# First version of a five-engine, hand-synchronised kernel for LayerNorm, masked linear attention, FiLM and the output projection

A Trainium2 kernel in raw Bass, reviewed for correctness before it was run.

## The reference

~~~python
import numpy as np
import jax
import jax.numpy as jnp
def _softmax(x, axis=-1):
    return jax.nn.softmax(x, axis=axis)
def _gelu(x):
    return jax.nn.gelu(x, approximate=True)
def _silu(x):
    return jax.nn.silu(x)
def _sigmoid(x):
    return jax.nn.sigmoid(x)
def _layernorm(x, axis=-1, eps=1e-05):
    m = jnp.mean(x, axis=axis, keepdims=True)
    v = jnp.var(x, axis=axis, keepdims=True)
    return (x - m) / jnp.sqrt(v + eps)
def _scatter_add(tgt, idx, src, axis=0):
    return tgt.at[idx].add(src)
def _segment_sum(src, seg, n):
    return jax.ops.segment_sum(src, seg, n)
kernel_name = 'mk_cond_seq_d1_seqx_r4_234aa5'
def setup_inputs(seed: int=0):
    np.random.seed(seed)
    _w = jnp.asarray
    def _rec_inputs():
        import jax
        import jax.numpy as jnp
        _rk = jax.random.key(seed)
        x = -0.0003929 + 0.9999 * jax.random.normal(jax.random.fold_in(_rk, 1), (32, 64, 256), jnp.float32)
        _lenS = 64 - jax.random.randint(jax.random.fold_in(_rk, 7), (32,), 0, max(1, 64 // 4) + 1, jnp.int32)
        _lenS2 = 64 - jax.random.randint(jax.random.fold_in(_rk, 8), (32,), 0, max(1, 64 // 4) + 1, jnp.int32)
        cond_2048 = 0.00782532 + 1.00527 * jax.random.normal(jax.random.fold_in(_rk, 11), (32, 512), jnp.float32)
        _validS = jnp.arange(64)[None, :] < _lenS[:, None]
        _validS2 = jnp.arange(64)[None, :] < _lenS2[:, None]
        _causal = jnp.tril(jnp.ones((64, 64), dtype=bool))
        mask_BxS_ik0 = jnp.where(jnp.broadcast_to(_validS[:, :], (32, 64)), 0, 1).astype(jnp.int32)
        return (x, cond_2048, mask_BxS_ik0)
    x, cond_2048, mask_BxS_ik0 = _rec_inputs()
    def _L0_cond_setup():
        import jax, jax.numpy as jnp
        import numpy as np
        H = 16
        LN_EPS = 1e-05
        def _layernorm(x, scale, bias):
            mu = jnp.mean(x, axis=-1, keepdims=True)
            var = jnp.var(x, axis=-1, keepdims=True)
            return (x - mu) * jax.lax.rsqrt(var + LN_EPS) * scale + bias
        key = jax.random.key(seed)
        ks = jax.random.split(key, 8)
        B, T, D, E = (4, 1024, 256, 512)
        s = 0.02
        return {'x': jax.random.normal(ks[0], (B, T, D), jnp.float32), 'emb': jax.random.normal(ks[1], (B, E), jnp.float32), 'src_mask': jax.random.randint(ks[2], (B, T), 0, 2).astype(jnp.int32), 'norm_scale': jnp.ones((D,), jnp.float32), 'norm_bias': jnp.zeros((D,), jnp.float32), 'Wq': jax.random.normal(ks[3], (D, D), jnp.float32) * s, 'bq': jnp.zeros((D,), jnp.float32), 'Wk': jax.random.normal(ks[4], (D, D), jnp.float32) * s, 'bk': jnp.zeros((D,), jnp.float32), 'Wv': jax.random.normal(ks[5], (D, D), jnp.float32) * s, 'bv': jnp.zeros((D,), jnp.float32), 'film_emb_W': jax.random.normal(ks[6], (E, 2 * D), jnp.float32) * s, 'film_emb_b': jnp.zeros((2 * D,), jnp.float32), 'film_norm_scale': jnp.ones((D,), jnp.float32), 'film_norm_bias': jnp.zeros((D,), jnp.float32), 'film_out_W': jax.random.normal(ks[7], (D, D), jnp.float32) * s, 'film_out_b': jnp.zeros((D,), jnp.float32)}
    _L0_cond_all = _L0_cond_setup()
    _L0_cond_in = {k: v for k, v in _L0_cond_all.items() if k in ('norm_scale', 'norm_bias', 'Wq', 'bq', 'Wk', 'bk', 'Wv', 'bv', 'film_emb_W', 'film_emb_b', 'film_norm_scale', 'film_norm_bias', 'film_out_W', 'film_out_b')}
    del _L0_cond_all
    return {'x': x, 'cond_2048': cond_2048, 'mask_BxS_ik0': mask_BxS_ik0, 'L0_cond_norm_scale': _L0_cond_in['norm_scale'], 'L0_cond_norm_bias': _L0_cond_in['norm_bias'], 'L0_cond_Wq': _L0_cond_in['Wq'], 'L0_cond_bq': _L0_cond_in['bq'], 'L0_cond_Wk': _L0_cond_in['Wk'], 'L0_cond_bk': _L0_cond_in['bk'], 'L0_cond_Wv': _L0_cond_in['Wv'], 'L0_cond_bv': _L0_cond_in['bv'], 'L0_cond_film_emb_W': _L0_cond_in['film_emb_W'], 'L0_cond_film_emb_b': _L0_cond_in['film_emb_b'], 'L0_cond_film_norm_scale': _L0_cond_in['film_norm_scale'], 'L0_cond_film_norm_bias': _L0_cond_in['film_norm_bias'], 'L0_cond_film_out_W': _L0_cond_in['film_out_W'], 'L0_cond_film_out_b': _L0_cond_in['film_out_b']}
def reference(x, cond_2048, mask_BxS_ik0, L0_cond_norm_scale, L0_cond_norm_bias, L0_cond_Wq, L0_cond_bq, L0_cond_Wk, L0_cond_bk, L0_cond_Wv, L0_cond_bv, L0_cond_film_emb_W, L0_cond_film_emb_b, L0_cond_film_norm_scale, L0_cond_film_norm_bias, L0_cond_film_out_W, L0_cond_film_out_b):
    import jax
    import jax.numpy as jnp
    def _L0_cond_ref(x, emb, src_mask, norm_scale, norm_bias, Wq, bq, Wk, bk, Wv, bv, film_emb_W, film_emb_b, film_norm_scale, film_norm_bias, film_out_W, film_out_b):
        import jax, jax.numpy as jnp
        import numpy as np
        H = 16
        LN_EPS = 1e-05
        def _layernorm(x, scale, bias):
            mu = jnp.mean(x, axis=-1, keepdims=True)
            var = jnp.var(x, axis=-1, keepdims=True)
            return (x - mu) * jax.lax.rsqrt(var + LN_EPS) * scale + bias
        B, T, D = x.shape
        dh = D // H
        xn = _layernorm(x, norm_scale, norm_bias)
        q = xn @ Wq + bq
        k = xn @ Wk + bk
        v = xn @ Wv + bv
        mask = (src_mask == 1)[:, :, None]
        k = jnp.where(mask, -jnp.inf, k)
        v = jnp.where(mask, 0.0, v)
        q = q.reshape(B, T, H, dh).transpose(0, 2, 1, 3)
        k = k.reshape(B, T, H, dh).transpose(0, 2, 1, 3)
        v = v.reshape(B, T, H, dh).transpose(0, 2, 1, 3)
        q = jax.nn.softmax(q, axis=-1)
        k = jax.nn.softmax(k, axis=2)
        attn = jnp.einsum('bhse,bhsd->bhed', k, v)
        y = jnp.einsum('bhtd,bhed->bhte', q, attn)
        y = y.transpose(0, 2, 1, 3).reshape(B, T, D)
        emb_out = jax.nn.silu(emb) @ film_emb_W + film_emb_b
        scale, shift = jnp.split(emb_out, 2, axis=-1)
        h = _layernorm(y, film_norm_scale, film_norm_bias) * (1.0 + scale[:, None, :]) + shift[:, None, :]
        h = jax.nn.silu(h) @ film_out_W + film_out_b
        return x + h
    x = _L0_cond_ref(x, cond_2048, mask_BxS_ik0, L0_cond_norm_scale, L0_cond_norm_bias, L0_cond_Wq, L0_cond_bq, L0_cond_Wk, L0_cond_bk, L0_cond_Wv, L0_cond_bv, L0_cond_film_emb_W, L0_cond_film_emb_b, L0_cond_film_norm_scale, L0_cond_film_norm_bias, L0_cond_film_out_W, L0_cond_film_out_b)
    return x
_drawn_inputs = setup_inputs
def setup_inputs(seed=0):
    import zlib
    import numpy as np
    out = dict(_drawn_inputs(seed))
    spreads = {'L0_cond_norm_scale': (1.0, 0.6),
     'L0_cond_norm_bias': (0.0, 0.1),
     'L0_cond_bq': (0.0, 0.336),
     'L0_cond_bk': (0.0, 0.8),
     'L0_cond_bv': (0.0, 0.1),
     'L0_cond_film_emb_b': (0.0, 0.279),
     'L0_cond_film_norm_scale': (1.0, 0.2),
     'L0_cond_film_norm_bias': (0.0, 0.43),
     'L0_cond_film_out_b': (0.0, 0.1)}
    factors = {}
    for name, (base, spread) in spreads.items():
        noise = np.random.default_rng([zlib.crc32(name.encode()), seed]).standard_normal(out[name].shape)
        drawn = base * np.exp(spread * noise) if base else spread * noise
        out[name] = jnp.asarray(drawn.astype(out[name].dtype))
    for name, factor in factors.items():
        out[name] = (out[name] * factor).astype(out[name].dtype)
    return out
~~~

## The kernel

A first version; none has passed the check yet.

The kernel runs the whole layer as a software pipeline over eight units of 256 tokens. Each engine walks eleven steps: four unrolled, one trip of a two-step loop, then five unrolled. Projections use float32r matmuls on high and low parts, with norm scale folded into the weights and biases and mask added through extra contraction rows. Attention becomes block-diagonal 128-wide matmuls, SiLU is computed through tanh so that one activation table suffices, and explicit semaphores order all five engines over double-buffered SBUF and eight PSUM banks.

~~~python
from contextlib import ExitStack
import concourse.bass as bass
from concourse import mybir
F32 = mybir.dt.float32
F32R = mybir.dt.float32r
I32 = mybir.dt.int32
ALU = mybir.AluOpType
ACT = mybir.ActivationFunctionType
X = mybir.AxisListType.X
P = 128
EPS = 1e-5
MASKED = -1e30
MASKED_EXP = -3e38
class Unit:
    def __init__(self, pair, side):
        self.pair, self.side = pair, side
    def back(self, n):
        return Unit(self.pair + (self.side - n) // 2, (self.side - n) % 2)
    def times(self, n, plus=0):
        return self.pair * (2 * n) + (self.side * n + plus)
    def within(self, units):
        return not isinstance(self.pair, int) or 0 <= self.times(1) < units
def wait(engine, semaphore, value):
    if not isinstance(value, int) or value > 0:
        engine.wait_ge(semaphore, value)
def build(nc, x, cond, mask, norm_scale, norm_bias, wq, bq, wk, bk, wv, bv, film_w, film_b,
          film_scale, film_bias, out_w, out_b, consts, out):
    B, T, D = x.shape
    E = cond.shape[1]
    HEAD = 16
    H = D // HEAD
    KD = D // P
    KE = E // P
    TILES = 2
    UT = TILES * P
    UNITS = B * T // UT
    UB = UT // T
    TB = P // T
    PAIR = 2 * HEAD
    G = P // PAIR
    V0, K0, O0 = D, 2 * D, 3 * D
    ROWS = PAIR + 1
    STEPS = UNITS + 3
    LOOP = (4, UNITS - 2)
    assert KD == 2 and UB == 4 and P % T == 0 and H * HEAD == D
    x_u = x.rearrange("b t d -> (b t) d").rearrange("(u j p) d -> p u j d", j=TILES, p=P)
    out_u = out.rearrange("b t d -> (b t) d").rearrange("(u j p) d -> p u j d", j=TILES, p=P)
    with ExitStack() as ctx:
        def sb(name, shape, dt=F32):
            return ctx.enter_context(nc.sbuf_tensor(name, shape, dt))
        def sem(name):
            return ctx.enter_context(nc.semaphore(name))
        def bank(name):
            return ctx.enter_context(nc.psum_tensor(name, [P, 512], F32))
        const = sb("const", [P, P + PAIR + P // HEAD])
        ident = const[:, 0:P]
        head_mask = const[:, P:P + PAIR]
        head_ones = const[:, P + PAIR:P + PAIR + P // HEAD]
        w_raw = sb("w_raw", [P, KD, 4 * D])
        w_hi = sb("w_hi", [P, KD, 4 * D], F32R)
        w_lo = sb("w_lo", [P, KD, 4 * D], F32R)
        w_full = sb("w_full", [P, KD, 4 * D])
        VECS = 6 * KD
        vec_rows = sb("vec_rows", [VECS, P])
        cols = sb("cols", [P, VECS])
        n_scale, n_bias, f_scale, f_bias = (cols[:, i * KD:(i + 1) * KD] for i in range(4))
        emb_b = cols[:, 4 * KD:6 * KD]
        emb_b1 = sb("emb_b1", [P, 2 * KD])
        nb_wide = sb("nb_wide", [P, KD, ROWS])
        b_raw = sb("b_raw", [ROWS, 4 * D])
        b_full = sb("b_full", [ROWS, 4 * D])
        b_rows = sb("b_rows", [ROWS, 4 * D], F32R)
        one_rows = sb("one_rows", [ROWS, P], F32R)
        kt_rows = sb("kt_rows", [65, D], F32R)
        tok_rows = sb("tok_rows", [65, B * T], F32R)
        mask_raw = sb("mask_raw", [65, B * T], I32)
        film_raw = sb("film_raw", [P, KE, 2 * D])
        cond_s = sb("cond_s", [B, E])
        cond_t = sb("cond_t", [B, E])
        cond_silu = sb("cond_silu", [B, E])
        condT = sb("condT", [P, KE, B])
        film_1 = sb("film_1", [P, KD, B])
        film_2 = sb("film_2", [P, KD, B])
        film_g = sb("film_g", [P, KD, B])
        film_s = sb("film_s", [P, KD, B])
        power = sb("power", [P, TILES])
        def two(name, shape, dt=F32):
            return [sb(f"{name}{i}", shape, dt) for i in range(2)]
        xa = two("xa", [P, TILES, D])
        xr = two("xr", [P, TILES, D])
        bn = two("bn", [P, TILES, 6])
        mv = two("mv", [P, TILES, 2])
        var_e = two("var_e", [P, TILES])
        neg_mu = two("neg_mu", [P, TILES])
        rstd = two("rstd", [P, TILES])
        shift = two("shift", [P, TILES])
        z = two("z", [P, TILES, D])
        z_hi = two("z_hi", [P, KD, UT], F32R)
        z_lo = two("z_lo", [P, KD, UT], F32R)
        k_max = two("k_max", [P, KD * UB])
        k_sum = two("k_sum", [P, KD * UB])
        k_rec = two("k_rec", [P, KD * UB])
        k_exp = two("k_exp", [P, KD, UT])
        k_soft = two("k_soft", [P, KD, UT])
        q_max = two("q_max", [P, TILES, H])
        q_sub = two("q_sub", [P, TILES, D])
        q_exp = two("q_exp", [P, TILES, D])
        v = two("v", [P, TILES, D])
        qk_t = two("qk_t", [P, TILES, 2, KD, P])
        a_diag = two("a_diag", [P, TB, TILES, KD, P])
        q_rec = two("q_rec", [P, TILES, H])
        y = two("y", [P, TILES, D])
        bn2 = two("bn2", [P, TILES, 6])
        mv2 = two("mv2", [P, TILES, 2])
        var_e2 = two("var_e2", [P, TILES])
        neg_mu2 = two("neg_mu2", [P, TILES])
        rstd2 = two("rstd2", [P, TILES])
        shift2 = two("shift2", [P, TILES])
        yn = two("yn", [P, TILES, D])
        hp = two("hp", [P, KD, UT])
        th = two("th", [P, KD, UT])
        h2 = two("h2", [P, KD, UT])
        h_hi = two("h_hi", [P, KD, UT], F32R)
        h_lo = two("h_lo", [P, KD, UT], F32R)
        res = two("res", [P, TILES, D])
        ps_z, ps_k, ps_qv0, ps_qv1, ps_t0, ps_t1, ps_a, ps_y = [bank(f"ps{i}") for i in range(8)]
        ps_qv = [ps_qv0, ps_qv1]
        ps_t = [ps_t0, ps_t1]
        ps_h = ps_t
        ps_o = ps_y
        A_COLS = TILES * KD * PAIR
        a_bank = [ps_a, ps_y]
        den_ps = ps_a[:, 256:256 + TILES * H].rearrange("p (j h) -> p j h", j=TILES)
        s_vec, s_vecps = sem("s_vec"), sem("s_vecps")
        s_const, s_cols, s_wk, s_w, s_brow, s_wo, s_mask, s_cond, s_film = map(
            sem, ["s_const", "s_cols", "s_wk", "s_w", "s_brow", "s_wo", "s_mask", "s_cond", "s_film"])
        s_zeros, s_power, s_full, s_split, s_nbw, s_brps, s_bfull, s_brdy, s_krows, s_maskrow = map(
            sem, ["s_zeros", "s_power", "s_full", "s_split", "s_nbw", "s_brps", "s_bfull", "s_brdy",
                  "s_krows", "s_maskrow"])
        s_ctanh, s_csilu, s_ctps, s_ct, s_fps, s_f1, s_filmdone = map(
            sem, ["s_ctanh", "s_csilu", "s_ctps", "s_ct", "s_fps", "s_f1", "s_filmdone"])
        x_in = [sem("x_in0"), sem("x_in1")]
        r_in = [sem("r_in0"), sem("r_in1")]
        stored = [sem("stored0"), sem("stored1")]
        bn_done, aggr_done, stats_x, rstd_x, shift_x, z_done = map(
            sem, ["bn_done", "aggr_done", "stats_x", "rstd_x", "shift_x", "z_done"])
        zt_full, zhi_done, zlo_done = map(sem, ["zt_full", "zhi_done", "zlo_done"])
        kt_full, kmax_done, kexp_done, krec_done, ksoft_done = map(
            sem, ["kt_full", "kmax_done", "kexp_done", "krec_done", "ksoft_done"])
        qv_full, qmax_done, qsub_done, qexp_done, v_done = map(
            sem, ["qv_full", "qmax_done", "qsub_done", "qexp_done", "v_done"])
        t_full, t_read = map(sem, ["t_full", "t_read"])
        a_full, a_read = map(sem, ["a_full", "a_read"])
        y_full, qrec_done, y_read = map(sem, ["y_full", "qrec_done", "y_read"])
        bn2_done, aggr2_done, stats_y, rstd_y, shift_y, yn_done = map(
            sem, ["bn2_done", "aggr2_done", "stats_y", "rstd_y", "shift_y", "yn_done"])
        h_full, film_act, film_dve, tanh_done, silu_done, hhi_done, hlo_done = map(
            sem, ["h_full", "film_act", "film_dve", "tanh_done", "silu_done", "hhi_done", "hlo_done"])
        o_full, res_done = map(sem, ["o_full", "res_done"])
        block = ctx.enter_context(nc.Block())
        def steps(engine, step):
            for s in range(LOOP[0]):
                step(Unit(s // 2, s % 2))
            with engine.Fori(LOOP[0] // 2, LOOP[1] // 2) as pair:
                step(Unit(pair, 0))
                step(Unit(pair, 1))
            for s in range(LOOP[1], STEPS):
                step(Unit(s // 2, s % 2))
        @block.sync
        def _(sp):
            def load_x(u):
                if u.within(UNITS):
                    wait(sp, z_done, u.times(TILES, -TILES))
                    sp.dma_start(xa[u.side][:], x_u[:, u.times(1)]).then_inc(x_in[u.side], 16)
            load_x(Unit(0, 0))
            for i, (vec, n) in enumerate(((norm_scale, KD), (norm_bias, KD), (film_scale, KD), (film_bias, KD),
                                          (film_b, 2 * KD))):
                sp.dma_start(vec_rows[i * KD:i * KD + n, :], vec.rearrange("(k p) -> k p", p=P)).then_inc(s_vec, 16)
            sp.dma_start(w_raw[:, :, K0:K0 + D], wk.rearrange("(k p) n -> p k n", p=P)).then_inc(s_wk, 16)
            sp.dma_start(mask_raw[64:65, :], mask.rearrange("(a b) t -> a (b t)", a=1)).then_inc(s_mask, 16)
            sp.dma_start(w_raw[:, :, 0:D], wq.rearrange("(k p) n -> p k n", p=P)).then_inc(s_w, 16)
            sp.dma_start(w_raw[:, :, V0:V0 + D], wv.rearrange("(k p) n -> p k n", p=P)).then_inc(s_w, 16)
            load_x(Unit(0, 1))
            for i, w in enumerate((bq, bv, bk, out_b)):
                sp.dma_start(b_raw[:, i * D:(i + 1) * D],
                             w.rearrange("(a n) -> a n", a=1).to_broadcast([ROWS, D])
                             ).then_inc(s_brow, 16)
            sp.dma_start(cond_s[:], cond).then_inc(s_cond, 16)
            sp.dma_start(film_raw[:], film_w.rearrange("(k p) n -> p k n", p=P)).then_inc(s_film, 16)
            sp.dma_start(w_raw[:, :, O0:O0 + D], out_w.rearrange("(k p) n -> p k n", p=P)).then_inc(s_wo, 16)
            def step(s):
                load_x(s.back(-2))
                u = s.back(2)
                if u.within(UNITS):
                    wait(sp, res_done, u.times(1, -1))
                    sp.dma_start(xr[u.side][:], x_u[:, u.times(1)]).then_inc(r_in[u.side], 16)
                u = s.back(3)
                if u.within(UNITS):
                    wait(sp, res_done, u.times(1, 1))
                    sp.dma_start(out_u[:, u.times(1)], res[u.side][:]).then_inc(stored[u.side], 16)
            steps(sp, step)
            for side in range(2):
                sp.wait_ge(stored[side], 16 * UNITS // 2)
        @block.gpsimd
        def _(pool):
            nc.gpsimd.memset(power[:], -0.5).then_inc(s_power, 1)
            nc.gpsimd.memset(tok_rows[:].bitcast(F32), 0.0).then_inc(s_zeros, 1)
            nc.gpsimd.memset(kt_rows[:].bitcast(F32), 0.0).then_inc(s_zeros, 1)
            nc.gpsimd.memset(one_rows[:].bitcast(F32), 0.0).then_inc(s_zeros, 1)
            pool.wait_ge(s_zeros, 3)
            for row in (0, 32):
                nc.gpsimd.memset(tok_rows[row:row + 1, :].bitcast(F32), 1.0).then_inc(s_zeros, 1)
                nc.gpsimd.memset(one_rows[row:row + 1, :].bitcast(F32), 1.0).then_inc(s_zeros, 1)
            nc.gpsimd.memset(kt_rows[64:65, :].bitcast(F32), 1.0).then_inc(s_zeros, 1)
            def normalise(u, stats, var, negative, scale, scale_done, offset, offset_done, used, src, dst, done):
                wait(pool, stats, u.times(1, 1))
                nc.gpsimd.tensor_tensor(scale[u.side][:], var[u.side][:], power[:], ALU.pow).then_inc(scale_done, 1)
                wait(pool, scale_done, u.times(1, 1))
                nc.gpsimd.tensor_tensor(offset[u.side][:], negative[u.side][:], scale[u.side][:],
                                        ALU.mult).then_inc(offset_done, 1)
                wait(pool, offset_done, u.times(1, 1))
                wait(pool, used, u.times(1, -1))
                for j in range(TILES):
                    nc.gpsimd.tensor_scalar(dst[u.side][:, j], src[u.side][:, j], scale[u.side][:, j:j + 1],
                                            offset[u.side][:, j:j + 1], ALU.mult, ALU.add).then_inc(done, 1)
            def z_of(u):
                normalise(u, stats_x, var_e, neg_mu, rstd, rstd_x, shift, shift_x, zt_full, xa, z, z_done)
            pool.wait_ge(s_power, 1)
            pool.wait_ge(s_zeros, 8)
            z_of(Unit(0, 0))
            z_of(Unit(0, 1))
            def step(s):
                u = s
                if u.within(UNITS):
                    wait(pool, krec_done, u.times(1, 1))
                    wait(pool, t_full, u.times(TILES, -TILES))
                    nc.gpsimd.tensor_tensor(
                        k_soft[u.side][:].rearrange("p k (b t) -> p (k b) t", t=T),
                        k_exp[u.side][:].rearrange("p k (b t) -> p (k b) t", t=T),
                        k_rec[u.side][:, :, None].to_broadcast([P, KD * UB, T]), ALU.mult).then_inc(ksoft_done, 1)
                u = s.back(2)
                if u.within(UNITS):
                    wait(pool, hhi_done, u.times(1, 1))
                    wait(pool, o_full, u.times(1, -1))
                    nc.gpsimd.tensor_tensor(h_lo[u.side][:], h2[u.side][:], h_hi[u.side][:].bitcast(F32),
                                            ALU.subtract).then_inc(hlo_done, 1)
                u = s.back(-2)
                if u.within(UNITS):
                    z_of(u)
                u = s.back(1)
                if u.within(UNITS):
                    normalise(u, stats_y, var_e2, neg_mu2, rstd2, rstd_y, shift2, shift_y, h_full, y, yn, yn_done)
            steps(pool, step)
        @block.scalar
        def _(act):
            act.dma_start(const[:], consts).then_inc(s_const, 16)
            def z_high(u):
                wait(act, zt_full, u.times(1, 1))
                wait(act, qv_full, u.times(TILES, -TILES))
                nc.scalar.activation(z_hi[u.side][:], ps_z[:].rearrange("p (k t) -> p k t", k=KD),
                                     ACT.Copy).then_inc(zhi_done, 1)
            z_high(Unit(0, 0))
            act.wait_ge(s_cond, 16)
            nc.scalar.activation(cond_t[:], cond_s[:], ACT.Tanh, scale=0.5).then_inc(s_ctanh, 1)
            def step(s):
                u = s.back(1)
                if u.within(UNITS):
                    wait(act, y_full, u.times(1, -1))
                    for j in range(TILES):
                        wait(act, t_full, u.times(TILES, j + 1))
                        nc.scalar.activation(qk_t[u.side][:, j].rearrange("p a k t -> p (a k t)"), ps_t[j][:],
                                             ACT.Copy).then_inc(t_read, 1)
                u = s
                if u.within(UNITS):
                    wait(act, kmax_done, u.times(1, 1))
                    wait(act, ksoft_done, u.times(1, -1))
                    for k in range(KD):
                        for b in range(UB):
                            n = k * UB + b
                            last = nc.scalar.activation(
                                k_exp[u.side][:, k, b * T:(b + 1) * T], ps_k[:, n * T:(n + 1) * T], ACT.Exp,
                                bias=k_max[u.side][:, n:n + 1], accum_out=k_sum[u.side][:, n:n + 1])
                    last.then_inc(kexp_done, 1)
                def v_of(u, j):
                    wait(act, qsub_done, u.times(TILES, j + 1))
                    wait(act, a_full, u.times(1, -1))
                    nc.scalar.activation(v[u.side][:, j], ps_qv[j][:, V0:V0 + D], ACT.Copy).then_inc(v_done, 1)
                if u.within(UNITS):
                    v_of(u, 0)
                u = s.back(2)
                if u.within(UNITS):
                    wait(act, h_full, u.times(1, 1))
                    wait(act, silu_done, u.times(1, -1))
                    for b in range(UB):
                        at = u.times(UB, b)
                        last = nc.scalar.activation(
                            hp[u.side][:, 0, b * T:(b + 1) * T], ps_h[0][:, b * T:(b + 1) * T], ACT.Identity,
                            bias=film_s[:, 0, bass.ds(at, 1)], scale=film_g[:, 0, bass.ds(at, 1)])
                    last.then_inc(film_act, 1)
                    wait(act, film_act, u.times(1, 1))
                    wait(act, film_dve, u.times(1, 1))
                    nc.scalar.activation(th[u.side][:], hp[u.side][:], ACT.Tanh, scale=0.5).then_inc(tanh_done, 1)
                    wait(act, silu_done, u.times(1, 1))
                    wait(act, o_full, u.times(1, -1))
                    nc.scalar.activation(h_hi[u.side][:], h2[u.side][:], ACT.Copy).then_inc(hhi_done, 1)
                u = s
                if u.within(UNITS):
                    v_of(u, 1)
                    wait(act, qsub_done, u.times(TILES, TILES))
                    wait(act, t_full, u.times(TILES, -TILES))
                    nc.scalar.activation(q_exp[u.side][:], q_sub[u.side][:], ACT.Exp).then_inc(qexp_done, 1)
                u = s.back(-1)
                if u.within(UNITS):
                    z_high(u)
            steps(act, step)
        @block.vector
        def _(dve):
            def stats(u, src, ready, ready_at, used, bn_t, bn_sem, mv_t, aggr_sem, var, negative, done):
                wait(dve, ready, ready_at)
                wait(dve, used, u.times(1, -1))
                for j in range(TILES):
                    last = nc.vector.bn_stats(bn_t[u.side][:, j], src[u.side][:, j])
                last.then_inc(bn_sem, 1)
                wait(dve, bn_sem, u.times(1, 1))
                for j in range(TILES):
                    last = nc.vector.bn_aggr(mv_t[u.side][:, j], bn_t[u.side][:, j])
                last.then_inc(aggr_sem, 1)
                wait(dve, aggr_sem, u.times(1, 1))
                nc.vector.tensor_scalar(var[u.side][:], mv_t[u.side][:, :, 1], EPS, None, ALU.add)
                nc.vector.tensor_scalar(negative[u.side][:], mv_t[u.side][:, :, 0], -1.0, None,
                                        ALU.mult).then_inc(done, 1)
            def x_stats(u):
                stats(u, xa, x_in[u.side], (u.pair + 1) * 16, shift_x, bn, bn_done, mv, aggr_done, var_e,
                      neg_mu, stats_x)
            def z_low(u):
                wait(dve, zhi_done, u.times(1, 1))
                nc.vector.tensor_tensor(z_lo[u.side][:], ps_z[:].rearrange("p (k t) -> p k t", k=KD),
                                        z_hi[u.side][:].bitcast(F32), ALU.subtract).then_inc(zlo_done, 1)
            def split(c, at):
                dve.wait_ge(s_full, at)
                nc.vector.tensor_copy(w_hi[:, :, c:c + D], w_full[:, :, c:c + D]).then_inc(s_full, 1)
                dve.wait_ge(s_full, at + 1)
                nc.vector.tensor_tensor(w_lo[:, :, c:c + D], w_full[:, :, c:c + D],
                                        w_hi[:, :, c:c + D].bitcast(F32), ALU.subtract).then_inc(s_split, 1)
            def scaled(c):
                for k in range(KD):
                    last = nc.vector.tensor_scalar(w_full[:, k, c:c + D], w_raw[:, k, c:c + D],
                                                   n_scale[:, k:k + 1], None, ALU.mult)
                last.then_inc(s_full, 1)
            x_stats(Unit(0, 0))
            dve.wait_ge(s_vecps, 1)
            nc.vector.tensor_copy(cols[:], ps_t0[:, 0:VECS]).then_inc(s_cols, 1)
            dve.wait_ge(s_cols, 1)
            dve.wait_ge(s_wk, 16)
            scaled(K0)
            split(K0, 1)
            x_stats(Unit(0, 1))
            for k in range(KD):
                last = nc.vector.tensor_copy(nb_wide[:, k], n_bias[:, k:k + 1].to_broadcast([P, ROWS]))
            last.then_inc(s_nbw, 1)
            dve.wait_ge(s_mask, 16)
            dve.wait_ge(s_zeros, 8)
            nc.vector.tensor_scalar(tok_rows[64:65, :], mask_raw[64:65, :], 1.0, MASKED, ALU.is_equal,
                                    ALU.mult).then_inc(s_maskrow, 1)
            dve.wait_ge(s_brow, 64)
            dve.wait_ge(s_brps, 1)
            nc.vector.tensor_tensor(b_full[:, 0:2 * D], b_raw[:, 0:2 * D], ps_a[0:ROWS, :], ALU.add)
            nc.vector.tensor_tensor(b_full[:, K0:K0 + D], b_raw[:, K0:K0 + D], ps_y[0:ROWS, 0:D], ALU.add)
            nc.vector.tensor_copy(b_full[:, O0:O0 + D], b_raw[:, O0:O0 + D]).then_inc(s_bfull, 1)
            dve.wait_ge(s_bfull, 1)
            nc.vector.tensor_copy(b_rows[:], b_full[:]).then_inc(s_bfull, 1)
            dve.wait_ge(s_bfull, 2)
            nc.vector.tensor_tensor(b_rows[32:33, :], b_full[32:33, :], b_rows[32:33, :].bitcast(F32),
                                    ALU.subtract).then_inc(s_brdy, 1)
            dve.wait_ge(s_brdy, 1)
            nc.vector.tensor_copy(kt_rows[0:1, :], b_rows[0:1, K0:K0 + D].bitcast(F32))
            nc.vector.tensor_copy(kt_rows[32:33, :], b_rows[32:33, K0:K0 + D].bitcast(F32)).then_inc(s_krows, 1)
            dve.wait_ge(s_w, 32)
            scaled(0)
            split(0, 3)
            scaled(V0)
            split(V0, 5)
            z_low(Unit(0, 0))
            dve.wait_ge(s_ctanh, 1)
            nc.vector.scalar_tensor_tensor(cond_silu[:], cond_t[:], 1.0, cond_s[:], ALU.add,
                                           ALU.mult).then_inc(s_csilu, 1)
            dve.wait_ge(s_wo, 16)
            nc.vector.tensor_scalar(w_full[:, :, O0:O0 + D], w_raw[:, :, O0:O0 + D], 0.5, None,
                                    ALU.mult).then_inc(s_full, 1)
            split(O0, 7)
            nc.vector.tensor_scalar(emb_b1[:], emb_b, 1.0, None, ALU.add).then_inc(s_f1, 1)
            dve.wait_ge(s_ctps, 1)
            nc.vector.tensor_copy(condT[:], ps_t1[:, 0:KE * B].rearrange("p (k b) -> p k b", k=KE)).then_inc(s_ct, 1)
            for side in range(2):
                last = nc.vector.memset(a_diag[side][:], 0.0)
            last.then_inc(s_f1, 1)
            dve.wait_ge(s_f1, 2)
            dve.wait_ge(s_fps, 1)
            for k in range(KD):
                nc.vector.tensor_scalar(film_1[:, k], ps_t0[:, k * B:(k + 1) * B], 0.5, emb_b1[:, k:k + 1],
                                        ALU.mult, ALU.add)
                last = nc.vector.tensor_scalar(film_2[:, k], ps_t0[:, (KD + k) * B:(KD + k + 1) * B], 0.5,
                                               emb_b[:, KD + k:KD + k + 1], ALU.mult, ALU.add)
            last.then_inc(s_f1, 1)
            dve.wait_ge(s_f1, 3)
            for k in range(KD):
                nc.vector.tensor_scalar(film_g[:, k], film_1[:, k], f_scale[:, k:k + 1], None, ALU.mult)
                last = nc.vector.scalar_tensor_tensor(film_s[:, k], film_1[:, k], f_bias[:, k:k + 1],
                                                      film_2[:, k], ALU.mult, ALU.add)
            last.then_inc(s_filmdone, 1)
            def q_of(u, j):
                wait(dve, qv_full, u.times(TILES, j + 1))
                wait(dve, qexp_done, u.times(1, -1))
                q = ps_qv[j][:, 0:D].rearrange("p (h c) -> p h c", c=HEAD)
                nc.vector.tensor_reduce(q_max[u.side][:, j], q, X, ALU.max).then_inc(qmax_done, 1)
                wait(dve, qmax_done, u.times(TILES, j + 1))
                nc.vector.tensor_tensor(q_sub[u.side][:, j].rearrange("p (h c) -> p h c", c=HEAD), q,
                                        q_max[u.side][:, j, :, None].to_broadcast([P, H, HEAD]),
                                        ALU.subtract).then_inc(qsub_done, 1)
            def step(s):
                u = s
                if u.within(UNITS):
                    wait(dve, kt_full, u.times(1, 1))
                    wait(dve, kexp_done, u.times(1, -1))
                    nc.vector.tensor_reduce(k_max[u.side][:], ps_k[:].rearrange("p (n t) -> p n t", t=T), X,
                                            ALU.max, negate=True).then_inc(kmax_done, 1)
                u = s.back(3)
                if u.within(UNITS):
                    wait(dve, o_full, u.times(1, 1))
                    wait(dve, r_in[u.side], (u.pair + 1) * 16)
                    wait(dve, stored[u.side], u.pair * 16)
                    nc.vector.tensor_tensor(res[u.side][:].rearrange("p j d -> p (j d)"), ps_o[:],
                                            xr[u.side][:].rearrange("p j d -> p (j d)"), ALU.add).then_inc(res_done, 1)
                u = s
                if u.within(UNITS):
                    q_of(u, 0)
                u = s.back(1)
                if u.within(UNITS):
                    wait(dve, a_full, u.times(1, 1))
                    wait(dve, y_full, u.times(1, -1))
                    for i in range(TB):
                        for g in range(G):
                            r = slice(g * PAIR, (g + 1) * PAIR)
                            last = nc.vector.tensor_tensor(
                                a_diag[u.side][r, i, :, :, r].rearrange("p j k c -> p (j k) c"),
                                a_bank[i][r, 0:A_COLS].rearrange("p (n c) -> p n c", c=PAIR),
                                head_mask[r, None, :].to_broadcast([PAIR, TILES * KD, PAIR]), ALU.mult)
                    last.then_inc(a_read, 1)
                u = s
                if u.within(UNITS):
                    wait(dve, kexp_done, u.times(1, 1))
                    wait(dve, ksoft_done, u.times(1, -1))
                    nc.vector.reciprocal(k_rec[u.side][:], k_sum[u.side][:]).then_inc(krec_done, 1)
                u = s.back(2)
                if u.within(UNITS):
                    wait(dve, h_full, u.times(1, 1))
                    for b in range(UB):
                        at = u.times(UB, b)
                        last = nc.vector.tensor_scalar(
                            hp[u.side][:, 1, b * T:(b + 1) * T], ps_h[1][:, b * T:(b + 1) * T],
                            film_g[:, 1, bass.ds(at, 1)], film_s[:, 1, bass.ds(at, 1)], ALU.mult, ALU.add)
                    last.then_inc(film_dve, 1)
                    wait(dve, tanh_done, u.times(1, 1))
                    wait(dve, hlo_done, u.times(1, -1))
                    nc.vector.scalar_tensor_tensor(h2[u.side][:].rearrange("p k t -> p (k t)"),
                                                   th[u.side][:].rearrange("p k t -> p (k t)"), 1.0,
                                                   hp[u.side][:].rearrange("p k t -> p (k t)"),
                                                   ALU.add, ALU.mult).then_inc(silu_done, 1)
                u = s
                if u.within(UNITS):
                    q_of(u, 1)
                u = s.back(-1)
                if u.within(UNITS):
                    z_low(u)
                u = s.back(-2)
                if u.within(UNITS):
                    x_stats(u)
                u = s.back(1)
                if u.within(UNITS):
                    wait(dve, y_full, u.times(1, 1))
                    nc.vector.reciprocal(q_rec[u.side][:], den_ps).then_inc(qrec_done, 1)
                    wait(dve, qrec_done, u.times(1, 1))
                    wait(dve, yn_done, u.times(TILES, -TILES))
                    nc.vector.tensor_tensor(
                        y[u.side][:].rearrange("p j (h c) -> p (j h) c", c=HEAD),
                        ps_y[:].rearrange("p (n c) -> p n c", c=HEAD),
                        q_rec[u.side][:].rearrange("p j h -> p (j h)")[:, :, None].to_broadcast([P, TILES * H, HEAD]),
                        ALU.mult).then_inc(y_read, 1)
                    stats(u, y, y_read, u.times(1, 1), shift_y, bn2, bn2_done, mv2, aggr2_done, var_e2,
                          neg_mu2, stats_y)
            steps(dve, step)
        @block.tensor
        def _(pe):
            def z_transposed(u):
                wait(pe, z_done, u.times(TILES, TILES))
                wait(pe, zlo_done, u.times(1, 0))
                for k in range(KD):
                    for j in range(TILES):
                        last = nc.tensor.transpose(ps_z[:, k * UT + j * P:k * UT + (j + 1) * P],
                                                   z[u.side][:, j, k * P:(k + 1) * P], ident)
                last.then_inc(zt_full, 1)
            def parts(hi, lo, other_hi, other_lo):
                return ((hi, other_hi), (hi, other_lo), (lo, other_hi))
            pe.wait_ge(s_const, 16)
            pe.wait_ge(s_vec, 16 * 5)
            nc.tensor.transpose(ps_t0[:, 0:VECS], vec_rows[:], ident[0:VECS, 0:VECS]).then_inc(s_vecps, 1)
            z_transposed(Unit(0, 0))
            pe.wait_ge(s_nbw, 1)
            pe.wait_ge(s_w, 32)
            for k in range(KD):
                nc.tensor.matmul(ps_a[0:ROWS, :], nb_wide[:, k], w_raw[:, k, 0:2 * D], start=k == 0, stop=k == KD - 1)
            for k in range(KD):
                last = nc.tensor.matmul(ps_y[0:ROWS, 0:D], nb_wide[:, k], w_raw[:, k, K0:K0 + D],
                                        start=k == 0, stop=k == KD - 1)
            last.then_inc(s_brps, 1)
            pe.wait_ge(s_csilu, 1)
            for k in range(KE):
                last = nc.tensor.transpose(ps_t1[:, k * B:(k + 1) * B], cond_silu[:, k * P:(k + 1) * P],
                                           ident[0:B, 0:B])
            last.then_inc(s_ctps, 1)
            pe.wait_ge(s_ct, 1)
            pe.wait_ge(s_film, 16)
            for c in range(2 * KD):
                for k in range(KE):
                    last = nc.tensor.matmul(ps_t0[:, c * B:(c + 1) * B], film_raw[:, k, c * P:(c + 1) * P],
                                            condT[:, k], start=k == 0, stop=k == KE - 1)
            last.then_inc(s_fps, 1)
            pe.wait_ge(s_split, 4)
            pe.wait_ge(s_krows, 1)
            pe.wait_ge(s_maskrow, 1)
            pe.wait_ge(s_zeros, 8)
            pe.wait_ge(s_filmdone, 1)
            def qv(u, j):
                wait(pe, qsub_done, u.times(TILES, j + 1 - TILES))
                wait(pe, v_done, u.times(TILES, j + 1 - TILES))
                t = slice(j * P, (j + 1) * P)
                nc.tensor.matmul(ps_qv[j][:], one_rows[:], b_rows[:, 0:2 * D], start=True, stop=False)
                for k in range(KD):
                    for n, (a, w) in enumerate(parts(z_hi, z_lo, w_hi, w_lo)):
                        last = nc.tensor.matmul(ps_qv[j][:], a[u.side][:, k, t], w[:, k, 0:2 * D],
                                                start=False, stop=k == KD - 1 and n == 2)
                last.then_inc(qv_full, 1)
            def step(s):
                u = s
                if u.within(UNITS):
                    wait(pe, zhi_done, u.times(1, 1))
                    wait(pe, zlo_done, u.times(1, 1))
                    wait(pe, kexp_done, u.times(1, 0))
                    for c in range(KD):
                        dst = ps_k[:, c * UT:(c + 1) * UT]
                        ch = slice(K0 + c * P, K0 + (c + 1) * P)
                        for k in range(KD):
                            for n, (a, w) in enumerate(parts(z_hi, z_lo, w_hi, w_lo)):
                                nc.tensor.matmul(dst, w[:, k, ch], a[u.side][:, k], start=k == 0 and n == 0,
                                                 stop=False)
                        last = nc.tensor.matmul(dst, kt_rows[:, c * P:(c + 1) * P],
                                                tok_rows[:, bass.ds(u.times(UT), UT)], start=False, stop=True)
                    last.then_inc(kt_full, 1)
                u = s.back(3)
                if u.within(UNITS):
                    wait(pe, hlo_done, u.times(1, 1))
                    y_unit = u.back(-1) if u.back(-1).within(UNITS) else u
                    wait(pe, y_read, y_unit.times(1, 1))
                    for j in range(TILES):
                        dst = ps_o[:, j * D:(j + 1) * D]
                        t = slice(j * P, (j + 1) * P)
                        for k in range(KD):
                            for n, (a, w) in enumerate(parts(h_hi, h_lo, w_hi, w_lo)):
                                nc.tensor.matmul(dst, a[u.side][:, k, t], w[:, k, O0:O0 + D],
                                                 start=k == 0 and n == 0, stop=False)
                        last = nc.tensor.matmul(dst, one_rows[:], b_rows[:, O0:O0 + D], start=False, stop=True)
                    last.then_inc(o_full, 1)
                u = s.back(1)
                if u.within(UNITS):
                    wait(pe, qexp_done, u.times(1, 1))
                    wait(pe, ksoft_done, u.times(1, 1))
                    wait(pe, film_act, u.times(1, -1))
                    wait(pe, film_dve, u.times(1, -1))
                    for j in range(TILES):
                        wait(pe, t_read, u.times(TILES, j + 1 - TILES))
                        for k in range(KD):
                            nc.tensor.transpose(ps_t[j][:, k * P:(k + 1) * P],
                                                q_exp[u.side][:, j, k * P:(k + 1) * P], ident)
                        for k in range(KD):
                            last = nc.tensor.transpose(ps_t[j][:, D + k * P:D + (k + 1) * P],
                                                       k_soft[u.side][:, k, j * P:(j + 1) * P], ident)
                        last.then_inc(t_full, 1)
                if s.within(UNITS):
                    qv(s, 0)
                if u.within(UNITS):
                    wait(pe, t_read, u.times(TILES, TILES))
                    wait(pe, v_done, u.times(TILES, TILES))
                    wait(pe, a_read, u.times(1, 0))
                    wait(pe, qrec_done, u.times(1, 0))
                    wait(pe, y_read, u.times(1, 0))
                    wait(pe, res_done, u.times(1, -1))
                    for j in range(TILES):
                        for k in range(KD):
                            for i in range(TB):
                                for g in range(G):
                                    r = slice(i * T, (i + 1) * T)
                                    c = slice(k * P + g * PAIR, k * P + (g + 1) * PAIR)
                                    at = (j * KD + k) * PAIR
                                    last = nc.tensor.matmul(
                                        a_bank[i][g * PAIR:(g + 1) * PAIR, at:at + PAIR], v[u.side][r, j, c],
                                        qk_t[u.side][r, j, 1].rearrange("p k t -> p (k t)")[:, c],
                                        start=True, stop=True)
                    last.then_inc(a_full, 1)
                h = s.back(2)
                if h.within(UNITS):
                    wait(pe, yn_done, h.times(TILES, TILES))
                    if not u.within(UNITS):
                        wait(pe, t_read, UNITS * TILES)
                    for k in range(KD):
                        for j in range(TILES):
                            last = nc.tensor.transpose(ps_h[k][:, j * P:(j + 1) * P],
                                                       yn[h.side][:, j, k * P:(k + 1) * P], ident)
                    last.then_inc(h_full, 1)
                if s.within(UNITS):
                    qv(s, 1)
                n = s.back(-1)
                if n.within(UNITS):
                    z_transposed(n)
                if u.within(UNITS):
                    wait(pe, a_read, u.times(1, 1))
                    for j in range(TILES):
                        for k in range(KD):
                            nc.tensor.matmul(den_ps[:, j, k * H // KD:(k + 1) * H // KD], qk_t[u.side][:, j, 0, k],
                                             head_ones, start=True, stop=True)
                        for k in range(KD):
                            for i in range(TB):
                                r = slice(i * T, (i + 1) * T)
                                last = nc.tensor.matmul(ps_y[r, j * D + k * P:j * D + (k + 1) * P],
                                                        qk_t[u.side][:, j, 0, k, r], a_diag[u.side][:, i, j, k],
                                                        start=True, stop=True)
                    last.then_inc(y_full, 1)
            steps(pe, step)
_INS = ["x", "cond_2048", "mask_BxS_ik0", "L0_cond_norm_scale", "L0_cond_norm_bias", "L0_cond_Wq", "L0_cond_bq",
        "L0_cond_Wk", "L0_cond_bk", "L0_cond_Wv", "L0_cond_bv", "L0_cond_film_emb_W", "L0_cond_film_emb_b",
        "L0_cond_film_norm_scale", "L0_cond_film_norm_bias", "L0_cond_film_out_W", "L0_cond_film_out_b"]
def kernel(**inputs):
    import numpy as np
    import concourse.bacc as bacc
    from concourse.bass_utils import run_bass_kernel_spmd
    nc = bacc.Bacc("TRN2", target_bir_lowering=False, num_devices=1)
    arrays, args = {}, []
    for name in _INS:
        a = np.ascontiguousarray(inputs[name])
        arrays[name] = a
        args.append(nc.dram_tensor(name, a.shape, mybir.dt.from_np(a.dtype), kind="ExternalInput").ap())
    p, head = np.arange(128), 16
    consts = np.concatenate([np.eye(128), p[:, None] % 32 // head == np.arange(32)[None] // head,
                             p[:, None] // head == np.arange(128 // head)[None]], axis=1).astype(np.float32)
    arrays["consts"] = consts
    args.append(nc.dram_tensor("consts", consts.shape, F32, kind="ExternalInput").ap())
    shape = inputs["x"].shape
    args.append(nc.dram_tensor("out", shape, F32, kind="ExternalOutput").ap())
    build(nc, *args)
    return run_bass_kernel_spmd(nc, [arrays], core_ids=[0]).results[0]["out"]
~~~

## The check

The check is the build for the chip, then a run in the instruction-level simulator with its race detector on. The run must end, and the outputs must be finite and agree with the reference within bounds. The ways it can end:

A. it passes
B. a data race: two accesses to the same memory (SBUF, PSUM or DRAM) that nothing orders, a PSUM bank conflict among them
C. a semaphore race: a wait that different increments can meet, or an increment or clear that is not ordered with a wait and can change what the wait sees
D. deadlock or hang: instructions wait on each other for ever, whether the build finds the cycle, the simulator stops, or the run times out
E. NaN or inf turns up in an output or on the way
F. wrong values: finite, but they differ from the reference by more than the check allows
G. a read of memory that was never written or still holds another tile's data, or an access out of bounds
H. the build refuses the kernel: no space, an operand or instruction that the hardware rules do not allow, or a check of the builder such as low-precision accumulation
I. the chip stops the program with an error

## The review, before the run

Numbers used: UNITS=8, STEPS=11, `LOOP = (4, 6)`, so `Fori(2, 3)` runs once and covers s=4 and s=5. Every `back(n)` unit in the loop is a real one.

**PSUM banks**
- `ps_z`: PE, then ACT (`zhi_done`), then DVE (`zlo_done`). PE returns on `zlo_done >= u`. Safe.
- `ps_k`: DVE takes the max, ACT takes exp, and PE waits for `kexp_done >= u`. Safe.
- `ps_qv[j]`: `v_of` waits for `qsub_done`, and PE waits for both at 2u+j-1. Safe.
- `ps_t`/`ps_h`: h(s-2) overwrites t(s-1) only after `t_read >= 2s`. At s=9 the explicit `wait(pe, t_read, UNITS * TILES)` replaces that wait. t(s-1) waits for film of unit s-3. For `ps_h`, ACT and DVE read different banks. Safe.
- `ps_y` is shared by y, o and the second `a_bank`.
  - o(s-3) waits for `y_read >= s-1`, or 8 at s=10.
  - a(s-1) waits for `res_done >= s-2`, which is exactly unit s-3.
  - At s=10 no `a` precedes o(7). `hlo_done >= 8` follows silu(7), which DVE issues after res(6). Closed.
- `ps_a`: the denominators land after `a_read >= u+1`. The next `a` waits for `qrec_done`. Safe.
- The two 64-row tiles write different banks (`a_bank[i]`). The PSUM page of the Trainium skill says row tiles must not share a bank at the same time.

**SBUF reuse**
- `z_hi`/`z_lo` are held by `qv_full >= 2u-2`, and `xa` by `z_done >= 2u-2`.
- `hp` and `th` are held by `silu_done`, `qk_t` and `a_diag` by `y_full`, `k_sum` by `ksoft_done`, and `yn` by `h_full`.
- Read-after-write on one engine has its own wait: `bn_sem`, `qmax_done`, `qrec_done`, `film_act`, `offset_done`, `s_f1`.
- PE reads the K columns of `w_raw` without waiting for `s_wk`. It waits for `s_nbw`, which DVE raises after its own `s_wk` wait. Ordered.

**Counts and deadlock**
- `s_zeros` reaches 3+4+1=8, `s_full` runs 1 to 8, `s_split` reaches 4, `s_vec` 80 and each `stored` 64.
- Each DMA stream reuses its semaphore only after the previous transfer was consumed.
- Within a step, every wait is met by the previous step or by an earlier point of another engine in the same step. ACT z_high(s+1) needs q_exp(s), which needs q(s,1); DVE issues that before z_low(s+1). PE y(s-1) needs `a_read`, issued well before DVE's y read. No cycle found.
- The setup chain also closes: `s_vecps` precedes z_transposed(0), and `s_csilu` precedes DVE's wait on `s_ctps`.

**Space and initialisation**
- SBUF comes to about 180 KB per partition against roughly 208 KB usable. The eight banks fit, and about 75 semaphores are used.
- `a_diag` is zeroed, all 65 constant rows are set, and `b_full` covers all 1024 columns. Accumulation groups sharing a bank run one after another.

**Maths**
- `a_bank[d, e]` is the sum over s of v[s,d]·k[s,e]. Contracting q over d matches `bhtd,bhed->bhte`.
- The 2·silu factors are cancelled by 0.5 in the FiLM projection and in `w_full` O0.
- The mask gives exp(-1e30 - max)=0, and every sequence keeps at least 48 tokens.
- Three-term high/low products keep the projections near fp32. The denominator is a sum of positive exponentials.

**Least trusted**
Legality cannot be closed from the code alone. The doubtful forms are:
- memsets written as `one_rows[:].bitcast(F32)` into operands of float32r matmuls;
- `ALU.pow` in a GpSimd `tensor_tensor`;
- 64×32 PE tiles whose output starts at partition 96 (the TensorE page of the Trainium skill allows that start);
- scalar operands picked by `bass.ds`, `film_s[:, 0, bass.ds(at, 1)]`.

The float32r memsets deserve the least trust, because their producer writes plain fp32. The values 0 and 1 are exact, so only a producer-dtype rule could refuse them.

Chances: A 0.54, B 0.09, C 0.03, D 0.05, E 0.02, F 0.06, G 0.02, H 0.18, I 0.01.

Forecast: A

## The result

The version passed the check.

## Why

The check passed. No earlier attempt and no run with a part left out is shown, so what follows is read from the code and each named slip is "not run".

**`ps_y` has three uses.** In PE step s the order is o(s-3), a(s-1), y(s-1).
- o(s-3) overwrites y(s-2). `wait(pe, y_read, y_unit.times(1, 1))` takes `y_unit` one unit later than `u` (up to s=9), so it asks for s-1. Waiting on `u` itself would ask for s-2, and PE could overwrite y(s-2) before the vector engine read it. That would be a race.
- a(s-1) overwrites o(s-3). `wait(pe, res_done, u.times(1, -1))` asks for s-2, which counts the residual add of unit s-3. The other waits in front of `a` do not depend on that add.
- y(s-1) overwrites the second `a_bank`. `wait(pe, a_read, u.times(1, 1))` covers it.
- At s=10 there is no `a`. o(7) still needs `hlo_done` at 8, which follows silu(7), and the vector engine issues that after the residual add of unit 6.

**`ps_t` doubles as `ps_h`.** `t_read` keeps h(s-2) behind the copies of t(s-1). Film reads of h(s-3) come before t(s-1) through `film_act` and `film_dve`. At s=9 there is no t, yet h(7) overwrites h(6). One wait that orders this is PE's own wait for o(6) earlier in the step, `wait(pe, hlo_done, u.times(1, 1))`, asking for 7. That count follows `hhi_done`, `silu_done`, `tanh_done` and then both film counts for unit 6. The `yn_done` wait in front of h(7) orders it too, because the vector engine reads y(7) after silu(6).

**Two readers of one bank take turns.** `ps_z` goes from scalar to vector by `zhi_done`. `ps_k` goes from vector to scalar by `kmax_done`. `ps_qv[j]` is copied by the scalar engine only after `qsub_done`. For `ps_h` each engine has its own bank.

**Bias rows.** `b_rows` holds high parts of the bias in rows 0 to 31 and the remainder in row 32. `one_rows` is zeroed and set to 1 only by `for row in (0, 32)`. Ones in all 33 rows would have added the high part 32 times.

**Mask.** `MASKED` is finite, so `ALU.is_equal` followed by `ALU.mult` gives 0 or -1e30. With -inf, the unmasked product 0 · inf would be NaN. A masked key's exponential is 0, so its value row need not be cleared.

**Orientation.** The `a_bank` matmul has `v` stationary and `k_soft` moving, which gives [d, e]. The y matmul contracts q over d, as `bhtd,bhed->bhte` asks. Swapping the two operands would have given finite, wrong values.

**Legality.** The pass shows that the build took the float32r memsets through `bitcast(F32)`, `ALU.pow` on GpSimd, outputs starting at partition 96 and scalar operands picked by `bass.ds`.

The pass does not say which waits are essential. Some look redundant: at s=9, `wait(pe, t_read, UNITS * TILES)` asks for 16, which a(7) already waited for at s=8. It also does not give the error margin, or say how the `Fori` would behave over more than its one trip.

## On a chip

The PSUM page of the Trainium skill says that two engines on one bank and quadrant at once end in an error and damaged data. By the code's waits this kernel avoids that, but no chip run is shown. Nothing shown says how closely the simulator's float32r rounding, GpSimd power or activation tables match the silicon.

## The review in hindsight

The forecast was right. The deciding step was following `ps_y` through its three uses with step numbers, the drain step s=10 included, where the usual `res_done` wait is missing.

One proof was incomplete. For `ps_t`/`ps_h` the review wrote "At s=9 the explicit `wait(pe, t_read, UNITS * TILES)` replaces that wait" and marked the bank safe. That wait protects only the reads of t. The hazard at s=9 is h(7) overwriting h(6) while the film step may still be reading it, and the review's guard for that, "t(s-1) waits for film of unit s-3", does not run at s=9 because t(8) does not exist. The place is sound because o(6) waits for `hlo_done` at 7 earlier in the same PE step, and the `yn_done` wait in front of h(7) covers it as well. The review used the `hlo_done` chain for `ps_y` at s=10 but did not apply it here.

The SBUF figure of about 180 KB is somewhat high. Adding the declared shapes gives 171,568 bytes, about 168 KiB, which changes nothing.

The 0.18 on a build refusal fell on forms the code alone could not settle, and the float32r memsets it trusted least were accepted.

## What to carry to other kernels

When one PSUM bank serves several stages of a software pipeline, list its writes in the producer's program order and name, for each overwrite, the wait that covers the last read by each reading engine. Do this again for the drain steps, where a stage and its waits drop out; here the cover at s=9 and s=10 comes from waits placed for another purpose. When a wait is meant to stand in for a missing one, check that it counts the same readers.
